# A change to a kernel

A Trainium2 kernel in Tile for eight cores. Each change is traced through the code before it is run; then its result is given, and at the end why.

## The inputs

From the reference program:

~~~python
kernel_name = 'mk_hybrid_d1_jaxref_r4_0f8b5d'
~~~

The reference program's inputs, by name, type and shape, before any split over the cores:

~~~text
L0_attn_a_x: bfloat16 [1, 2048, 512]
L0_attn_a_q_kernel: bfloat16 [512, 512]
L0_attn_a_k_kernel: bfloat16 [512, 128]
L0_attn_a_v_kernel: bfloat16 [512, 128]
L0_attn_a_out_kernel: bfloat16 [512, 512]
L0_attn_b_W_in: bfloat16 [512, 2096]
L0_attn_b_conv_w: bfloat16 [1056, 4]
L0_attn_b_conv_b: bfloat16 [1056]
L0_attn_b_A_log: bfloat16 [16]
L0_attn_b_D_skip: bfloat16 [16]
L0_attn_b_dt_bias: bfloat16 [16]
L0_attn_b_norm_w: bfloat16 [1024]
L0_attn_b_W_out: bfloat16 [1024, 512]
L0_ffn_gate_w: bfloat16 [1408, 512]
L0_ffn_up_w: bfloat16 [1408, 512]
L0_ffn_down_w: bfloat16 [512, 1408]
L0_ffn_gate_s: bfloat16 [1408]
L0_ffn_up_s: bfloat16 [1408]
L0_ffn_down_s: bfloat16 [512]
~~~

## The kernel

This version passes the check below. Parts that the changes do not touch are left out, as marked.

~~~python
import numpy as np
import concourse.bass as bass
from concourse import mybir
BF = mybir.dt.bfloat16
F32 = mybir.dt.float32
I32 = mybir.dt.int32
AF = mybir.ActivationFunctionType
ALU = mybir.AluOpType
AX = mybir.AxisListType
ALLCORES = ("core_a", "core_b", "hbm")
GRP = [list(range(8))]
NI = 11
def input_shard_spec():
    return {"L0_attn_a_x": (None, ALLCORES, None)}
def _tables():
    import ml_dtypes
    p = np.arange(128)
    ident = np.eye(128)
    t1 = (p[:, None] > p[None, :]).astype(np.float32)
    t2 = (p[:, None] <= p[None, :]).astype(np.float32)
    bd = ((p[:, None] // 16) == (np.arange(512)[None, :] // 64)).astype(np.float32)
    ones = np.ones((128, 128))
# ... lines 23 to 29 left out
    rope = np.concatenate([cos, sin], 1).astype(ml_dtypes.bfloat16)
# ... lines 31 to 38 left out
def kernel(tc, ins, outs):
    nc = tc.nc
    V, S, T, G = nc.vector, nc.scalar, nc.tensor, nc.gpsimd
# ... lines 42 to 49 left out
    with ExitStack() as es:
        P = es.enter_context(tc.sbuf_pool(name="pp", bufs=1))
        W = es.enter_context(tc.sbuf_pool(name="ww", bufs=2))
        def pt(shape, dt, name):
            return P.tile(shape, dt, name=name)
        def wt(shape, dt, name, bufs=None):
            return W.tile(shape, dt, name=name, tag=name, **({} if bufs is None else {"bufs": bufs}))
        P0P = tc.sbuf_pool(name="p0s", bufs=1)
        P0 = P0P.__enter__()
        def w0(shape, dt, name):
            return P0.tile(shape, dt, name=name, tag=name, bufs=2)
        def p0t(shape, dt, name):
            return P0.tile(shape, dt, name=name)
        S.preload_act_table_set("natural_log_exp_and_others")
        xt = pt([128, 2, 512], BF, "xt")
        xv = x_d[0].rearrange("(n p) c -> p n c", p=128)
        nc.sync.dma_start(out=xt[:, 0, :], in_=xv[:, 0, :])
        nc.scalar.dma_start(out=xt[:, 1, :], in_=xv[:, 1, :])
        cst = pt([128, 1024], BF, "cst")
        nc.scalar.dma_start(out=cst[:], in_=const_d[:, :])
# ... lines 70 to 73 left out
        bdm = cst[:, 512:1024]
        wqkv = p0t([128, 4, 768], BF, "wqkv")
        nc.sync.dma_start(out=wqkv[:, :, 512:640], in_=ins["L0_attn_a_k_kernel"].rearrange("(k p) n -> p k n", p=128))
        nc.scalar.dma_start(out=wqkv[:, :, 640:768], in_=ins["L0_attn_a_v_kernel"].rearrange("(k p) n -> p k n", p=128))
        rope = pt([128, 2, 64], BF, "rope")
        nc.sync.dma_start(out=rope[:], in_=rope_d[bass.ds(pid * 256, 256), :].rearrange("(n p) c -> p n c", p=128))
        nc.sync.dma_start(out=wqkv[:, :, 0:512], in_=ins["L0_attn_a_q_kernel"].rearrange("(k p) n -> p k n", p=128))
        x1 = pt([128, 2, 512], F32, "x1")
        x2 = pt([128, 2, 512], F32, "x2")
# ... lines 83 to 102 left out
        with nc.allow_non_contiguous_dma(reason="small parameter loads"):
# ... lines 104 to 112 left out
            nc.sync.dma_start(out=cw[:], in_=ins["L0_attn_b_conv_w"][0:1024, :].rearrange("(k p) w -> p k w", p=128))
            nc.sync.dma_start(out=cwB[:], in_=ins["L0_attn_b_conv_w"][1024:1040, :].unsqueeze(0).to_broadcast([8, 16, 4]))
            nc.sync.dma_start(out=cwC[:], in_=ins["L0_attn_b_conv_w"][1040:1056, :].unsqueeze(0).to_broadcast([8, 16, 4]))
            nc.sync.dma_start(out=cbr[:], in_=ins["L0_attn_b_conv_b"].rearrange("(o c) -> o c", o=1))
            nc.sync.dma_start(out=dtb[:], in_=ins["L0_attn_b_dt_bias"].rearrange("(o c) -> o c", o=1))
            nc.sync.dma_start(
                out=alog[:], in_=ins["L0_attn_b_A_log"].rearrange("(o c) -> o c", o=1).to_broadcast([128, 16])
            )
            for e in range(2):
                nc.sync.dma_start(
                    out=dsk[64 * e : 64 * e + 64, :],
                    in_=ins["L0_attn_b_D_skip"].rearrange("(k e) -> e k", e=2)[e : e + 1, :].to_broadcast([64, 8]),
                )
            nc.sync.dma_start(out=nw[:], in_=ins["L0_attn_b_norm_w"].rearrange("(k p) -> p k", p=128))
        eps = pt([128, 2], F32, "eps")
        V.memset(eps[:, 0:1], 1e-5)
        V.memset(eps[:, 1:2], 1e-6)
        def rsq_act(var, n, scale, eps_col, name):
            l = wt([128, n], F32, name + "_l")
            S.activation(l[:], var, AF.Ln, bias=eps[:, eps_col : eps_col + 1], scale=scale)
            r = wt([128, n], F32, name + "_r")
            S.activation(r[:], l[:], AF.Exp, scale=-0.5)
            return r
        def rsq_newton(var, eps_v, name):
            v = wt([128, 1], F32, name + "_v")
            V.tensor_scalar(v[:], var, eps_v, None, op0=ALU.add)
            yi = wt([128, 1], I32, name + "_i")
            V.tensor_scalar(yi[:], v[:].bitcast(I32), 1, None, op0=ALU.logical_shift_right)
            y = wt([128, 1], F32, name + "_y0")
            V.tensor_scalar(y[:].bitcast(I32), yi[:], -1, 1597463007, op0=ALU.mult, op1=ALU.add)
            hv = wt([128, 1], F32, name + "_hv")
            V.tensor_scalar(hv[:], v[:], -0.5, None, op0=ALU.mult)
            for it in range(3):
                a = wt([128, 1], F32, f"{name}_a{it}")
# ... lines 147 to 149 left out
                y = y2
            return y
        def layernorm_gen(src, dst, bank, fast=False, wait=0):
            st = wt([128, 6], F32, "bst")
            V.bn_stats(st[:], src)
            mv = wt([128, 2], F32, "bmv")
            V.bn_aggr(mv[:], st[:])
            if fast:
                r = rsq_act(mv[:, 1:2], 1, 1.0, 0, "lnr")
            else:
                r = rsq_newton(mv[:, 1:2], 1e-5, "lnn")
            xn = wt([128, 512], BF, "xn")
            V.tensor_scalar(xn[:], src, mv[:, 0:1], r[:], op0=ALU.subtract, op1=ALU.mult)
            for _ in range(wait):
                yield
            tp = bank(BF)
            for k in range(4):
                T.transpose(tp[:, 128 * k : 128 * k + 128], xn[:, 128 * k : 128 * k + 128], ident)
            V.tensor_copy(dst, tp[:, 0:512].rearrange("p (k t) -> p k t", k=4))
        def layernorm_T(src, dst, bank, fast=False):
            for _ in layernorm_gen(src, dst, bank, fast):
                pass
        def rsq(var, scale, eps_col, name):
            return rsq_act(var, 1, scale, eps_col, name)
        KVW = 256 + 2 * 136
        send = p0t([128, KVW], BF, "send")
        vsend = send[:, 256:KVW].rearrange("p (c g d) -> p c g d", c=2, g=4)
        V.memset(send[:, 256:KVW], 1.0)
        kv = pt([128, 8, KVW], BF, "kv")
        qT = pt([128, 2, 2, 4, 128], BF, "qT")
        PS = tc.psum_pool(name="p0", bufs=1)
        ps0 = PS.__enter__()
        def p0bank(dt=F32):
            return ps0.tile([128, 512] if dt == F32 else [128, 1024], dt, name="b0" if dt == F32 else "b016", tag="b0", bufs=3)
        with tc.manual_schedule(engines={mybir.EngineType.PE, mybir.EngineType.Activation}):
            xnT1 = p0t([128, 2, 4, 128], BF, "xnT1")
            pk = ps0.tile([128, 2, 256], F32, name="pk")
            pq = [ps0.tile([128, 512], F32, name=f"pq{h}") for h in range(2)]
            for h in range(2):
                layernorm_T(xt[:, h, :], xnT1[:, h], p0bank, fast=True)
                for k in range(4):
                    T.matmul(pk[:, h, :], lhsT=xnT1[:, h, k, :], rhs=wqkv[:, k, 512:768], start=(k == 0), stop=(k == 3))
            ssk = pt([128, 2], F32, "ssk")
            ssq = pt([128, 2], F32, "ssq")
            def rope_apply(src, r, h, nh, nm):
                b = w0([128, nh, 2, 16], BF, "b" + nm)
                S.activation(b[:].rearrange("p a b c -> p (a b c)"), src, AF.Copy)
                rr = w0([128, 64], BF, "rr" + nm)
                V.tensor_scalar(rr[:], rope[:, h, :], r, None, op0=ALU.mult)
                a = w0([128, nh, 32], BF, "a" + nm)
                bb = w0([128, nh, 2, 16], BF, "bb" + nm)
                V.tensor_tensor(a[:], b[:].rearrange("p a b c -> p a (b c)"), rr[:, 0:32].unsqueeze(1).to_broadcast([128, nh, 32]), op=ALU.mult)
                for e in range(2):
                    sb = rr[:, 32 + 16 * e : 48 + 16 * e].unsqueeze(1).to_broadcast([128, nh, 16])
                    V.tensor_tensor(bb[:, :, e, :], b[:, :, 1 - e, :], sb, op=ALU.mult)
                return a, bb
            for h in range(2):
                sq = w0([128, 128], BF, "sqk")
                S.activation(sq[:], pk[:, h, 0:128], AF.Square, accum_out=ssk[:, h : h + 1])
            rk = rsq_act(ssk[:], 2, 1.0 / 128, 1, "rmsk")
            for k in range(4):
                T.matmul(pq[0][:], lhsT=xnT1[:, 0, k, :], rhs=wqkv[:, k, 0:512], start=(k == 0), stop=(k == 3))
            pkt = p0bank()
            kb = P0.tile([128, 2, 4, 2, 16], BF, name="kb")
            V.tensor_copy(kb[:].rearrange("p h g b c -> p h (g b c)"), pk[:, :, 0:128])
            kr = P0.tile([128, 2, 64], BF, name="kr")
            V.tensor_tensor(kr[:], rope[:], rk[:].unsqueeze(2).to_broadcast([128, 2, 64]), op=ALU.mult)
            ka = P0.tile([128, 2, 4, 32], BF, name="ka")
            kbb = P0.tile([128, 2, 4, 2, 16], BF, name="kbb")
            V.tensor_tensor(ka[:], kb[:].rearrange("p h g b c -> p h g (b c)"), kr[:, :, 0:32].unsqueeze(2).to_broadcast([128, 2, 4, 32]), op=ALU.mult)
            for e in range(2):
                V.tensor_tensor(kbb[:, :, :, e, :], kb[:, :, :, 1 - e, :], kr[:, :, 32 + 16 * e : 48 + 16 * e].unsqueeze(2).to_broadcast([128, 2, 4, 16]), op=ALU.mult)
            kf = P0.tile([128, 2, 128], BF, name="kf")
            V.tensor_tensor(kf[:].rearrange("p h c -> p (h c)"), ka[:].rearrange("p h g d -> p (h g d)"), kbb[:].rearrange("p h g b c -> p (h g b c)"), op=ALU.add)
            for h in range(2):
                S.activation(vsend[:, h, :, 0:32], pk[:, h, 128:256].rearrange("p (g d) -> p g d", g=4), AF.Copy)
                for u in range(2):
                    T.matmul(
                        pkt[64 * h : 64 * h + 64, 128 * u : 128 * u + 128],
                        lhsT=kf[:, h, 64 * u : 64 * u + 64],
                        rhs=ident,
                        start=True,
                        stop=True,
                        tile_position=(0, 64 * h),
                        skip_group_check=True,
                    )
            V.tensor_copy(send[:, 0:256], pkt[:, 0:256])
            with tc.collective(replica_groups=GRP, shared_outs=[kv[:]], sems=1) as cc:
                (rs,) = cc.sems
                inc = cc.remote_dma_broadcast_einops(kv[:], send[:], remote_sem=rs, repeat="R p c -> S p R c")
                cc.wait_inc(rs, inc, acquire=[kv[:]])
            with nc.allow_non_contiguous_dma(reason="weight loads"):
                for w_, src in (
                    (wo, ins["L0_attn_a_out_kernel"].rearrange("(k p) n -> p k n", p=128)),
                    (win, ins["L0_attn_b_W_in"].rearrange("(k p) n -> p k n", p=128)),
                    (wout, ins["L0_attn_b_W_out"].rearrange("(k p) n -> p k n", p=128)),
                ):
                    G.tensor_copy(w_[0:1, 0, 0:1], kv[0:1, 0, 0:1])
                    nc.sync.dma_start(out=w_[:], in_=src)
            for k in range(4):
                T.matmul(pq[1][:], lhsT=xnT1[:, 1, k, :], rhs=wqkv[:, k, 0:512], start=(k == 0), stop=(k == 3))
            for h in range(2):
                sq = w0([128, 512], BF, "sqq")
                S.activation(sq[:], pq[h][:], AF.Square, accum_out=ssq[:, h : h + 1])
            rq = rsq_act(ssq[:], 2, 1.0 / 512, 1, "rmsq")
            for h in range(2):
                a, bb = rope_apply(pq[h][:], rq[:, h : h + 1], h, 16, "q")
                f = w0([128, 2, 4, 2, 32], BF, "fq")
                for u in range(2):
                    V.tensor_tensor(
                        f[:, u].rearrange("p j e d -> p e j d"),
                        a[:].rearrange("p (u e j) d -> p u e j d", u=2, e=2)[:, u],
                        bb[:].rearrange("p (u e j) b c -> p u e j (b c)", u=2, e=2)[:, u],
                        op=ALU.add,
                    )
                for u in range(2):
                    pt_ = p0bank()
                    for j in range(4):
                        for c in range(2):
                            T.matmul(
                                pt_[64 * c : 64 * c + 64, 128 * j : 128 * j + 128],
                                lhsT=f[:, u, j].rearrange("p e d -> p (e d)"),
                                rhs=ident,
                                start=True,
                                stop=True,
                                tile_position=(0, 64 * c),
                                skip_group_check=True,
                            )
                    V.tensor_copy(qT[:, h, u].rearrange("p j t -> p (j t)"), pt_[:])
            S.preload_act_table_set("exp_and_others")
        f32s = pt([128, 64], F32, "f32s")
        def f32copy(off, src, n):
            V.tensor_copy(f32s[:, off : off + n], src)
            return f32s[:, off : off + n]
        PS.__exit__(None, None, None)
        P0P.__exit__(None, None, None)
        LATE = es.enter_context(tc.sbuf_pool(name="late", bufs=1, reuse_waits="tile"))
        def lt_(shape, dt, name):
            return LATE.tile(shape, dt, name=name)
        diag = lt_([128, 8, 4, 128], BF, "diag")
        wsend = diag[:].rearrange("p k w t -> p (k w t)")[:, 0:3072].rearrange("p (a n c) -> p a n c", a=2, n=3)
        WA = [pt([128, 8, 3, 512], BF, f"WA{a}") for a in range(2)]
        def weights():
            gsf = f32copy(0, gs[:], 2)
            usf = f32copy(2, us[:], 2)
            dsf = f32copy(4, dsc[:], 4)
            for a in range(2):
                V.tensor_scalar(gw[:, a, :], gw[:, a, :], gsf[:, a : a + 1], None, op0=ALU.mult)
                V.tensor_scalar(uw[:, a, :], uw[:, a, :], usf[:, a : a + 1], None, op0=ALU.mult)
                for k in range(4):
                    V.tensor_scalar(dw[:, a, k, :], dw[:, a, k, :], dsf[:, k : k + 1], None, op0=ALU.mult)
                yield
                tp = mbank(BF)
                for k in range(4):
                    T.transpose(tp[:, 128 * k : 128 * k + 128], gw[:, a, 128 * k : 128 * k + 128], ident)
                    T.transpose(tp[:, 512 + 128 * k : 640 + 128 * k], uw[:, a, 128 * k : 128 * k + 128], ident)
                V.tensor_copy(wsend[:, a, 0:2, :].rearrange("p n c -> p (n c)"), tp[:])
                yield
                tp = mbank(BF)
                for k in range(4):
                    T.transpose(tp[:, 128 * k : 128 * k + 128], dw[:, a, k, :], ident)
                V.tensor_copy(wsend[:, a, 2, :], tp[:, 0:512])
                yield
                with tc.collective(replica_groups=GRP, shared_outs=[WA[a][:]], sems=1) as cc:
                    (rs,) = cc.sems
                    ov = WA[a][:].rearrange("p r n c -> p r (n c)")
                    inc = cc.remote_dma_broadcast_einops(ov, wsend[:, a].rearrange("p n c -> p (n c)"), remote_sem=rs, repeat="R p c -> S p R c")
                    cc.wait_inc(rs, inc, acquire=[WA[a][:]])
        def unit(n):
            return (0, n) if n < 8 else (1, n - 3)
        def gT(k, n):
            a, r = unit(n)
            return WA[a][:, r, 0, 128 * k : 128 * k + 128]
        def uT(k, n):
            a, r = unit(n)
            return WA[a][:, r, 1, 128 * k : 128 * k + 128]
        def dT(n):
            a, r = unit(n)
            return WA[a][:, r, 2, :]
        PSA = tc.psum_pool(name="pa", bufs=1)
        pa = PSA.__enter__()
        def mbank(dt=F32):
            if dt == F32:
                return pa.tile([128, 512], F32, name="mb", tag="mb")
            return pa.tile([128, 1024], BF, name="mb16", tag="mb")
        encT = pt([128, 2, 4, 128], BF, "encT")
        SC = float(1.0 / np.sqrt(np.float32(32.0)))
        pending = []
        def attention():
            def scores(h, u, r):
                sp = [pa.tile([128, 2, 512], F32, name="sp", tag="sp", bufs=3) for _ in range(2)]
                for c in range(2):
                    for e in range(2):
                        o = 64 * c + 32 * e
                        T.matmul(
                            sp[c][:, e, :],
                            lhsT=kv[o : o + 32, r, 128 * u : 128 * u + 128],
                            rhs=qT[o : o + 32, h, u].rearrange("p j t -> p (j t)"),
                            start=True,
                            stop=True,
                            tile_position=(o, 0),
                        )
                return sp
            steps = [(h, u, r) for h in range(2) for u in range(2) for r in range(8)]
            nxt = scores(*steps[0])
            for i, (h, u, r) in enumerate(steps):
                sp = nxt
                if r == 0:
                    acc = pa.tile([128, 8, 34], F32, name="acc", tag="acc")
                prs = []
                for c in range(2):
                    pr = wt([128, 2, 512], BF, "pr", bufs=4)
                    S.activation(pr[:], sp[c][:], AF.Exp, scale=SC)
                    prs.append(pr)
                if i + 1 < len(steps):
                    nxt = scores(*steps[i + 1])
                def pv(c, prs=prs, acc=acc, u=u, r=r):
                    for e in range(2):
                        for j in range(4):
                            o = 256 + 136 * c + 34 * (2 * u + e)
                            T.matmul(
                                acc[:, 4 * e + j, 0:33],
                                lhsT=prs[c][:, e, 128 * j : 128 * j + 128],
                                rhs=kv[:, r, o : o + 33],
                                start=(r == 0 and c == 0 and e == 0 and j == 0),
                                stop=(r == 7 and c == 1 and e == 1 and j == 3),
                                skip_group_check=True,
                            )
                pv(0)
                yield
                pv(1)
                if r == 7:
                    rcp = wt([128, 8], F32, "rcp")
                    V.reciprocal(rcp[:], acc[:, :, 32])
                    enc = wt([128, 8, 32], BF, "enc")
                    V.tensor_tensor(enc[:], acc[:, :, 0:32], rcp[:].unsqueeze(2).to_broadcast([128, 8, 32]), op=ALU.mult)
                    def finish(enc=enc, u=u, h=h):
                        tp = mbank(BF)
                        ev = enc[:].rearrange("p a b -> p (a b)")
                        for e in range(2):
                            T.transpose(tp[:, 128 * e : 128 * e + 128], ev[:, 128 * e : 128 * e + 128], ident)
                        V.tensor_copy(encT[:, h, 2 * u : 2 * u + 2, :], tp[:, 0:256].rearrange("p (e t) -> p e t", e=2))
                    pending.append(finish)
        A = pt([128, 16], F32, "A")
        winBC = pt([128, 4, 2, 8, 16], BF, "winBC")
        cbz = pt([128, 1280], BF, "cbz")
        dtz = pt([128, 16], BF, "dtz")
        diagB = lt_([128, 4, 128], BF, "diagB")
        diagC = lt_([128, 4, 128], BF, "diagC")
        diagD = lt_([128, 8, 128], BF, "diagD")
        zs = lt_([128, 8, 256], BF, "zs")
        xpre = lt_([128, 10, 259], BF, "xpre")
        cwf = pt([128, 40], F32, "cwf")
        bwz = lt_([128, 2, 2, 8, 128], BF, "bwz")
        def weights_b():
            G.memset(cbz[:], 0.0)
            G.memset(dtz[:], 0.0)
            G.tensor_copy(cbz[0:1, 0:1024], cbr[:, 0:1024])
            G.tensor_copy(dtz[0:1, :], dtb[:])
            for m in range(2):
                o = 2048 + 16 * m
                G.tensor_copy(winBC[:, :, m], win[:, :, o : o + 16].unsqueeze(2).to_broadcast([128, 4, 8, 16]))
                o = 1024 + 16 * m
                G.tensor_copy(
                    cbz[0:1, 1024 + 128 * m : 1152 + 128 * m].rearrange("p (a b) -> p a b", a=8),
                    cbr[:, o : o + 16].unsqueeze(1).to_broadcast([1, 8, 16]),
                )
            for c in range(2):
                G.memset(bwz[:, c], 0.0)
            yield
            G.tensor_copy(cwf[:, 0:32], cw[:].rearrange("p k w -> p (k w)"))
            G.tensor_copy(cwf[:, 32:36], cwB[:])
            G.tensor_copy(cwf[:, 36:40], cwC[:])
            for k in range(8):
                for w in range(4):
                    G.tensor_scalar(diag[:, k, w, :], ident, cwf[:, 4 * k + w : 4 * k + w + 1], None, op0=ALU.mult)
                yield
            for w in range(4):
                G.tensor_scalar(diagB[:, w, :], ident, cwf[:, 32 + w : 33 + w], None, op0=ALU.mult)
                G.tensor_scalar(diagC[:, w, :], ident, cwf[:, 36 + w : 37 + w], None, op0=ALU.mult)
            G.tensor_copy(f32s[:, 26:34], dsk[:])
            G.tensor_copy(f32s[:, 34:42], nw[:])
            dskf, nwf = f32s[:, 26:34], f32s[:, 34:42]
            yield
            for k in range(8):
                G.tensor_scalar(diagD[:, k, :], ident, dskf[:, k : k + 1], None, op0=ALU.mult)
                G.tensor_scalar(wout[:, k, :], wout[:, k, :], nwf[:, k : k + 1], None, op0=ALU.mult)
                yield
            al = wt([128, 16], F32, "al")
            G.tensor_scalar(al[:], alog[:], 87.0, None, op0=ALU.min)
            ae = wt([128, 16], F32, "ae")
            S.activation(ae[:], al[:], AF.Exp)
            G.tensor_scalar(A[:], ae[:], -1.0, None, op0=ALU.mult)
            yield
        x3 = x1
        xn3T = pt([128, 4, 259], BF, "xn3T")
        def ffn(xin, h, xout, bank, tanh=False, fast=False, split=False):
            xT = wt([128, 4, 128], BF, "fxT")
            yield from layernorm_gen(xin, xT[:], bank, fast=fast, wait=3 if tanh else 0)
            yield
            if not tanh and not split:
                S.preload_act_table_set("silu_and_others")
            hid = wt([128, NI, 128], BF, "hid")
            sg = wt([128, NI, 128], BF, "sg", bufs=1)
            step = 3 if tanh else 4
            for n0 in range(0, NI, step):
                n1 = min(NI, n0 + step)
# ... lines 457 to 462 left out
                sgv = sg[:, n0:n1, :].rearrange("p n t -> p (n t)")
                if tanh:
                    gb = wt([128, 384], BF, "gb")
                    V.tensor_copy(gb[:, 0:w], pg[:, 0:w])
                    yield
                    th = wt([128, 384], BF, "th")
                    S.activation(th[:, 0:w], gb[:, 0:w], AF.Tanh, scale=0.5)
                    hg_ = wt([128, 384], BF, "hgt")
                    V.tensor_scalar(hg_[:, 0:w], th[:, 0:w], 0.5, 0.5, op0=ALU.mult, op1=ALU.add)
                    V.tensor_tensor(sgv, hg_[:, 0:w], gb[:, 0:w], op=ALU.mult)
                else:
                    S.activation(sgv, pg[:, 0:w], AF.Silu)
                pu = bank()
                for n in range(n0, n1):
                    o = 128 * (n - n0)
                    for k in range(4):
                        T.matmul(pu[:, o : o + 128], lhsT=uT(k, n), rhs=xT[:, k, :], start=(k == 0), stop=(k == 3))
                V.tensor_tensor(hid[:, n0:n1, :].rearrange("p n t -> p (n t)"), sgv, pu[:, 0:w], op=ALU.mult)
                yield
            if not tanh and not split:
                S.preload_act_table_set("natural_log_exp_and_others")
            po = bank()
            for n in range(NI):
                T.matmul(po[:], lhsT=hid[:, n, :], rhs=dT(n), start=(n == 0), stop=(n == NI - 1))
                if tanh and n % 3 == 2:
                    yield True
            V.tensor_tensor(xout, xin, po[:], op=ALU.add)
            yield
        def chain1(h, bank, tanh=False):
            po = bank()
            for j in range(4):
                T.matmul(po[:], lhsT=encT[:, h, j, :], rhs=wo[:, j, :], start=(j == 0), stop=(j == 3))
                if tanh and j == 1:
                    yield True
            V.tensor_tensor(x1[:, h, :], xt[:, h, :], po[:], op=ALU.add)
            yield
            yield from ffn(x1[:, h, :], h, x2[:, h, :], bank, tanh=tanh, fast=not tanh)
            yield from layernorm_gen(x2[:, h, :], xn3T[:, :, 3 + 128 * h : 131 + 128 * h], bank, fast=not tanh, wait=3 if tanh else 0)
            yield
        def run(gen):
            for _ in gen:
                pass
        actorder = es.enter_context(tc.manual_schedule(engines={mybir.EngineType.Activation}))
        cur = [mbank]
        def anybank(dt=F32):
            return cur[0](dt)
        with tc.manual_schedule(engines={mybir.EngineType.PE}):
            holding = False
            side = weights()
            for i, _ in enumerate(attention()):
                if not holding:
                    while pending:
                        pending.pop(0)()
                if i == 8:
                    run(side)
                    run(weights_b())
                if i == 17:
                    side = chain1(0, anybank, tanh=True)
                if i != 16:
                    holding = bool(next(side, False))
            while holding:
                holding = bool(next(side, False))
            while pending:
                pending.pop(0)()
        PSA.__exit__(None, None, None)
        PSB = tc.psum_pool(name="pb", bufs=8)
        pb = PSB.__enter__()
        def bank(dt=F32):
            if dt == F32:
                return pb.tile([128, 512], F32, name="xb", tag="xb")
            return pb.tile([128, 1024], BF, name="xb16", tag="xb")
        cur[0] = bank
        if True:
            S.preload_act_table_set("natural_log_exp_and_others")
            hs = pt([128, 4, 3], BF, "hs")
            hg = pt([128, 9, 12], BF, "hg")
            V.memset(hg[:, 0, :], 0.0)
            xs = lt_([128, 10, 256], BF, "xs")
            xdt = lt_([128, 2, 1024], BF, "xdt")
            xT_ = lt_([128, 2, 1024], BF, "xT_")
            dtA = pt([128, 2, 16], BF, "dtA")
            dtR = pt([128, 2, 16, 16], BF, "dtR")
            ecum = pt([128, 2, 2, 128], BF, "ecum")
            cp = pt([128, 2, 2, 128], BF, "cp")
            tot = pt([128, 2, 2], F32, "tot")
            etot = pt([128, 2, 2], F32, "etot")
            S0 = pt([128, 2, 2, 64], F32, "S0")
            Mt = kv[:].rearrange("p r c -> p (r c)")[:, 0:4096].rearrange("p (c h t) -> p c h t", c=2, h=16)
            gath = win[:].rearrange("p k n -> p (k n)")[:, 0:8192].rearrange("p (r n c) -> p r n c", r=8, n=2)
            osend = encT[:].rearrange("p h k t -> p h (k t)")
            def inx(h, q):
                c0 = 3 + 128 * h
                px = bank()
                nm = 4 if q < 2 else 2
                for m in range(nm):
                    for k in range(4):
                        if q < 2:
                            o = 1024 + 128 * (4 * q + m)
                            lt = win[:, k, o : o + 128]
                        else:
                            lt = winBC[:, k, m].rearrange("p a b -> p (a b)")
                        T.matmul(px[:, 128 * m : 128 * m + 128], lhsT=lt, rhs=xn3T[:, k, c0 : c0 + 128], start=(k == 0), stop=(k == 3))
                V.tensor_copy(xpre[:, 4 * q : 4 * q + nm, c0 : c0 + 128], px[:, 0 : 128 * nm].rearrange("p (m t) -> p m t", m=nm))
            def inz(h, q):
                c0 = 3 + 128 * h
                pz = bank()
                for m in range(4):
                    n = 4 * q + m
                    for k in range(4):
                        T.matmul(pz[:, 128 * m : 128 * m + 128], lhsT=win[:, k, 128 * n : 128 * n + 128], rhs=xn3T[:, k, c0 : c0 + 128], start=(k == 0), stop=(k == 3))
                S.activation(zs[:, 4 * q : 4 * q + 4, 128 * h : 128 * h + 128], pz[:].rearrange("p (m t) -> p m t", m=4), AF.Silu)
            def conv(h, q):
                t0 = 128 * h
                pc = bank()
                nm = 4 if q < 2 else 2
                for i in range(nm):
                    m = 4 * q + i
                    o = 128 * i
                    for w in range(4):
                        dg = diag[:, m, w, :] if m < 8 else (diagB if m == 8 else diagC)[:, w, :]
                        T.matmul(pc[:, o : o + 128], lhsT=dg, rhs=xpre[:, m, t0 + w : t0 + w + 128], start=(w == 0), stop=False)
                    T.matmul(pc[:, o : o + 128], lhsT=cbz[:, 128 * m : 128 * m + 128], rhs=ones, start=False, stop=True)
                S.activation(xs[:, 4 * q : 4 * q + nm, t0 : t0 + 128], pc[:, 0 : 128 * nm].rearrange("p (m t) -> p m t", m=nm), AF.Silu)
            run(chain1(1, bank))
            run(side)
            V.tensor_copy(hs[:], xn3T[:, :, 256:259])
            with tc.collective(replica_groups=GRP, shared_outs=[hg[:, 1:9, :]], sems=1) as cc:
# ... lines 590 to 593 left out
            for c in range(2):
                for k in range(4):
                    T.matmul(pd[:, 16 * c : 16 * c + 16], lhsT=xn3T[:, k, 3 + 128 * c : 131 + 128 * c], rhs=win[:, k, 2080:2096], start=(k == 0), stop=False)
                T.matmul(pd[:, 16 * c : 16 * c + 16], lhsT=ones, rhs=dtz[:], start=False, stop=True)
            ab = wt([128, 32], F32, "ab")
            mx = wt([128, 32], F32, "mx")
            V.tensor_scalar(mx[:], pd[:, 0:32], 0.0, None, op0=ALU.max)
            V.scalar_tensor_tensor(ab[:], pd[:, 0:32], 0.0, mx[:], op0=ALU.min, op1=ALU.subtract)
            e1 = wt([128, 32], F32, "e1")
            S.activation(e1[:], ab[:], AF.Exp)
            l1 = wt([128, 32], F32, "l1")
            S.activation(l1[:], e1[:], AF.Ln, bias=1.0)
            dt = pt([128, 2, 16], F32, "dt")
            V.tensor_tensor(dt[:].rearrange("p c h -> p (c h)"), mx[:], l1[:], op=ALU.add)
            da = wt([128, 2, 16], F32, "da")
            V.tensor_tensor(da[:], dt[:], A[:].unsqueeze(1).to_broadcast([128, 2, 16]), op=ALU.mult)
            V.tensor_scalar(dtA[:], da[:], -104.0, None, op0=ALU.max)
            V.tensor_copy(dtR[:], dtA[:].unsqueeze(3).to_broadcast([128, 2, 16, 16]))
            for q in range(3):
                inx(1, q)
            pf = bank()
            T.matmul(pf[:, 0:32], lhsT=T1, rhs=dtA[:].rearrange("p c h -> p (c h)"), start=True, stop=True)
            ef = wt([128, 32], F32, "ef")
            S.activation(ef[:], pf[:, 0:32], AF.Exp)
            wv = pt([128, 2, 16], F32, "wv")
            V.tensor_tensor(wv[:].rearrange("p c h -> p (c h)"), ef[:], dt[:].rearrange("p c h -> p (c h)"), op=ALU.mult)
            pcu = bank()
            for c in range(2):
                for g in range(2):
                    o = 256 * c + 128 * g
                    T.matmul(pcu[:, o : o + 128], lhsT=dtR[:, c, 8 * g : 8 * g + 8, :].rearrange("p a b -> p (a b)"), rhs=T2, start=True, stop=True)
            S.activation(ecum[:].rearrange("p c g t -> p (c g t)"), pcu[:], AF.Exp)
            V.tensor_copy(tot[:], pcu[:].rearrange("p (c g t) -> p c g t", c=2, g=2)[:, :, :, 127])
            S.activation(etot[:], tot[:], AF.Exp)
            def decay(c, q):
                t1s = wt([128, 4, 128], BF, "t1s")
                V.tensor_tensor(t1s[:], T1.unsqueeze(1).to_broadcast([128, 4, 128]), dtA[:, c, 4 * q : 4 * q + 4].unsqueeze(2).to_broadcast([128, 4, 128]), op=ALU.mult)
                pl = bank()
                for m in range(4):
                    T.matmul(pl[:, 128 * m : 128 * m + 128], lhsT=t1s[:, m, :], rhs=T2, start=True, stop=True)
                S.activation(Mt[:, c, 4 * q : 4 * q + 4, :].rearrange("p m t -> p (m t)"), pl[:], AF.Exp)
            for q in range(3):
# ... lines 636 to 642 left out
            for m in range(10):
                for k in range(4):
                    if m < 8:
                        o = 1024 + 128 * m
                        lt = win[:, k, o : o + 128]
                    else:
                        lt = winBC[:, k, m - 8].rearrange("p a b -> p (a b)")
                    T.matmul(ph[:, 4 * m : 4 * m + 3], lhsT=lt, rhs=halo[:, 3 * k : 3 * k + 3], start=(k == 0), stop=(k == 3))
            V.tensor_copy(xpre[:, :, 0:3], ph[:, 0:40].rearrange("p (m f) -> p m f", m=10)[:, :, 0:3])
            S.preload_act_table_set("silu_and_others")
            def chunk_state(c):
# ... lines 654 to 658 left out
                for g in range(2):
                    dst = bwz[:, c, g].rearrange("p h m -> p (h m)")
                    dst = bass.AP(dst.tensor, dst.offset, [list(dst.ap[0]), [144, 8], [1, 16]])
                    V.tensor_tensor(dst, bt[:].unsqueeze(1).to_broadcast([128, 8, 16]), wv[:, c, 8 * g : 8 * g + 8].unsqueeze(2).to_broadcast([128, 8, 16]), op=ALU.mult)
                tp = bank(BF)
                for k in range(8):
# ... lines 665 to 671 left out
            def chunk_mask(c):
                tsl = slice(128 * c, 128 * c + 128)
                hq = "p (h q) -> p h q"
                V.tensor_tensor(xdt[:, c, :].rearrange(hq, h=16), xT_[:, c, :].rearrange(hq, h=16), dt[:, c].unsqueeze(2).to_broadcast([128, 16, 64]), op=ALU.mult)
                pg = bank()
                T.matmul(pg[:, 0:128], lhsT=xs[0:16, 8, tsl], rhs=xs[0:16, 9, tsl], start=True, stop=True)
                gm = wt([128, 128], BF, "gm")
                V.tensor_tensor(gm[:], pg[:, 0:128], T2, op=ALU.mult)
                V.tensor_tensor(cp[:, c], ecum[:, c], xs[:, 9, tsl].unsqueeze(1).to_broadcast([128, 2, 128]), op=ALU.mult)
                for q in range(4):
                    V.tensor_tensor(Mt[:, c, 4 * q : 4 * q + 4, :], Mt[:, c, 4 * q : 4 * q + 4, :], gm[:].unsqueeze(1).to_broadcast([128, 4, 128]), op=ALU.mult)
# ... lines 683 to 734 left out
            H = pt([128, 2, 2, 64], BF, "H")
# ... lines 736 to 784 left out
~~~

## The check

Each version is built for the chip and then run in the instruction-level simulator with its race detector on. The run must end, and the outputs must be finite and agree with the reference within bounds. A version can fail by a data race, a semaphore race, a deadlock, NaN or inf, wrong values, a read of memory that it has not written, or a refusal by the build. The simulator fills memory that was never written with NaN and refuses most reads of bytes that still belong to an earlier tile. Tile gives a tile its slot at its first write; tiles of one tag take their slots in the order in which the code first writes them, while other ready work may be reordered; a deadlock over slots is found when the kernel is built. The race detector takes semaphore waits and drains, with what follows from them, as order. Queue order serves between TensorE's matmuls and transposes, except in the row-tile case below; on another engine it does not order a compute instruction's write after an earlier compute instruction's read, whatever the distance. It also counts as data races, when nothing orders them, two engines on one PSUM bank and 32-partition quadrant, reads included; two matmuls from different row tiles of one tiling mode into one bank and quadrant; and two Pool instructions in which different Q7 cores both read or both write the same 16 partitions, the cores being counted from each operand's start partition. A wait on an engine's compute instruction covers its earlier compute instructions. Most reads of SBUF or PSUM bytes last written under another tensor's name are refused, padding included.

## Change 1, to the kernel above

~~~diff
--- before.py
+++ after.py
@@ -177,39 +177,38 @@
         V.memset(send[:, 256:KVW], 1.0)
         kv = pt([128, 8, KVW], BF, "kv")
         qT = pt([128, 2, 2, 4, 128], BF, "qT")
-        PS = tc.psum_pool(name="p0", bufs=1)
-        ps0 = PS.__enter__()
-        def p0bank(dt=F32):
-            return ps0.tile([128, 512] if dt == F32 else [128, 1024], dt, name="b0" if dt == F32 else "b016", tag="b0", bufs=3)
+        PSA = tc.psum_pool(name="pa", bufs=1)
+        pa = PSA.__enter__()
+        def sptile():
+            return pa.tile([128, 2, 512], F32, name="sp", tag="sp", bufs=3)
+        def mbank(dt=F32):
+            if dt == F32:
+                return pa.tile([128, 512], F32, name="mb", tag="mb")
+            return pa.tile([128, 1024], BF, name="mb16", tag="mb")
         with tc.manual_schedule(engines={mybir.EngineType.PE, mybir.EngineType.Activation}):
             xnT1 = p0t([128, 2, 4, 128], BF, "xnT1")
-            pk = ps0.tile([128, 2, 256], F32, name="pk")
-            pq = [ps0.tile([128, 512], F32, name=f"pq{h}") for h in range(2)]
+            spa, spb, spc = sptile(), sptile(), sptile()
+            pk = spa[:, 0, :].rearrange("p (h c) -> p h c", h=2)
+            pkt = spa[:, 1, :]
+            pq = [spc[:, h, :] for h in range(2)]
+            tps = [spb[:, h, :].bitcast(BF) for h in range(2)]
+            lns = [layernorm_gen(xt[:, h, :], xnT1[:, h], lambda dt, h=h: tps[h], fast=True, wait=1) for h in range(2)]
             for h in range(2):
-                layernorm_T(xt[:, h, :], xnT1[:, h], p0bank, fast=True)
+                next(lns[h])
+            for h in range(2):
+                for _ in lns[h]:
+                    pass
+            for h in range(2):
                 for k in range(4):
                     T.matmul(pk[:, h, :], lhsT=xnT1[:, h, k, :], rhs=wqkv[:, k, 512:768], start=(k == 0), stop=(k == 3))
             ssk = pt([128, 2], F32, "ssk")
             ssq = pt([128, 2], F32, "ssq")
-            def rope_apply(src, r, h, nh, nm):
-                b = w0([128, nh, 2, 16], BF, "b" + nm)
-                S.activation(b[:].rearrange("p a b c -> p (a b c)"), src, AF.Copy)
-                rr = w0([128, 64], BF, "rr" + nm)
-                V.tensor_scalar(rr[:], rope[:, h, :], r, None, op0=ALU.mult)
-                a = w0([128, nh, 32], BF, "a" + nm)
-                bb = w0([128, nh, 2, 16], BF, "bb" + nm)
-                V.tensor_tensor(a[:], b[:].rearrange("p a b c -> p a (b c)"), rr[:, 0:32].unsqueeze(1).to_broadcast([128, nh, 32]), op=ALU.mult)
-                for e in range(2):
-                    sb = rr[:, 32 + 16 * e : 48 + 16 * e].unsqueeze(1).to_broadcast([128, nh, 16])
-                    V.tensor_tensor(bb[:, :, e, :], b[:, :, 1 - e, :], sb, op=ALU.mult)
-                return a, bb
             for h in range(2):
                 sq = w0([128, 128], BF, "sqk")
                 S.activation(sq[:], pk[:, h, 0:128], AF.Square, accum_out=ssk[:, h : h + 1])
             rk = rsq_act(ssk[:], 2, 1.0 / 128, 1, "rmsk")
             for k in range(4):
-                T.matmul(pq[0][:], lhsT=xnT1[:, 0, k, :], rhs=wqkv[:, k, 0:512], start=(k == 0), stop=(k == 3))
-            pkt = p0bank()
+                T.matmul(pq[0], lhsT=xnT1[:, 0, k, :], rhs=wqkv[:, k, 0:512], start=(k == 0), stop=(k == 3))
             kb = P0.tile([128, 2, 4, 2, 16], BF, name="kb")
             V.tensor_copy(kb[:].rearrange("p h g b c -> p h (g b c)"), pk[:, :, 0:128])
             kr = P0.tile([128, 2, 64], BF, name="kr")
@@ -247,14 +246,23 @@
                     G.tensor_copy(w_[0:1, 0, 0:1], kv[0:1, 0, 0:1])
                     nc.sync.dma_start(out=w_[:], in_=src)
             for k in range(4):
-                T.matmul(pq[1][:], lhsT=xnT1[:, 1, k, :], rhs=wqkv[:, k, 0:512], start=(k == 0), stop=(k == 3))
-            for h in range(2):
+                T.matmul(pq[1], lhsT=xnT1[:, 1, k, :], rhs=wqkv[:, k, 0:512], start=(k == 0), stop=(k == 3))
+            def q_start(h):
                 sq = w0([128, 512], BF, "sqq")
-                S.activation(sq[:], pq[h][:], AF.Square, accum_out=ssq[:, h : h + 1])
-            rq = rsq_act(ssq[:], 2, 1.0 / 512, 1, "rmsq")
-            for h in range(2):
-                a, bb = rope_apply(pq[h][:], rq[:, h : h + 1], h, 16, "q")
-                f = w0([128, 2, 4, 2, 32], BF, "fq")
+                S.activation(sq[:], pq[h], AF.Square, accum_out=ssq[:, h : h + 1])
+                rq = rsq_act(ssq[:, h : h + 1], 1, 1.0 / 512, 1, "rmsq")
+                b = w0([128, 16, 2, 16], BF, "bq")
+                S.activation(b[:].rearrange("p a b c -> p (a b c)"), pq[h], AF.Copy)
+                return b, rq
+            def q_finish(h, b, rq):
+                rr = w0([128, 64], BF, "rrq")
+                V.tensor_scalar(rr[:], rope[:, h, :], rq[:], None, op0=ALU.mult)
+                a = w0([128, 16, 32], BF, "aq")
+                bb = w0([128, 16, 2, 16], BF, "bbq")
+                V.tensor_tensor(a[:], b[:].rearrange("p a b c -> p a (b c)"), rr[:, 0:32].unsqueeze(1).to_broadcast([128, 16, 32]), op=ALU.mult)
+                for e in range(2):
+                    V.tensor_tensor(bb[:, :, e, :], b[:, :, 1 - e, :], rr[:, 32 + 16 * e : 48 + 16 * e].unsqueeze(1).to_broadcast([128, 16, 16]), op=ALU.mult)
+                f = pt([128, 2, 4, 2, 32], BF, f"fq{h}")
                 for u in range(2):
                     V.tensor_tensor(
                         f[:, u].rearrange("p j e d -> p e j d"),
@@ -262,8 +270,9 @@
                         bb[:].rearrange("p (u e j) b c -> p u e j (b c)", u=2, e=2)[:, u],
                         op=ALU.add,
                     )
+                yield
                 for u in range(2):
-                    pt_ = p0bank()
+                    pt_ = mbank()
                     for j in range(4):
                         for c in range(2):
                             T.matmul(
@@ -276,12 +285,17 @@
                                 skip_group_check=True,
                             )
                     V.tensor_copy(qT[:, h, u].rearrange("p j t -> p (j t)"), pt_[:])
+                    yield
+            q0 = q_start(0)
+            for _ in q_finish(0, *q0):
+                pass
+            q1 = q_finish(1, *q_start(1))
+            next(q1)
             S.preload_act_table_set("exp_and_others")
         f32s = pt([128, 64], F32, "f32s")
         def f32copy(off, src, n):
             V.tensor_copy(f32s[:, off : off + n], src)
             return f32s[:, off : off + n]
-        PS.__exit__(None, None, None)
         P0P.__exit__(None, None, None)
         LATE = es.enter_context(tc.sbuf_pool(name="late", bufs=1, reuse_waits="tile"))
         def lt_(shape, dt, name):
@@ -326,18 +340,12 @@
         def dT(n):
             a, r = unit(n)
             return WA[a][:, r, 2, :]
-        PSA = tc.psum_pool(name="pa", bufs=1)
-        pa = PSA.__enter__()
-        def mbank(dt=F32):
-            if dt == F32:
-                return pa.tile([128, 512], F32, name="mb", tag="mb")
-            return pa.tile([128, 1024], BF, name="mb16", tag="mb")
         encT = pt([128, 2, 4, 128], BF, "encT")
         SC = float(1.0 / np.sqrt(np.float32(32.0)))
         pending = []
         def attention():
             def scores(h, u, r):
-                sp = [pa.tile([128, 2, 512], F32, name="sp", tag="sp", bufs=3) for _ in range(2)]
+                sp = [sptile() for _ in range(2)]
                 for c in range(2):
                     for e in range(2):
                         o = 64 * c + 32 * e
@@ -508,22 +516,21 @@
             return cur[0](dt)
         with tc.manual_schedule(engines={mybir.EngineType.PE}):
             holding = False
-            side = weights()
+            def first_side():
+                yield from q1
+                yield from weights()
+            side = first_side()
             for i, _ in enumerate(attention()):
                 if not holding:
                     while pending:
                         pending.pop(0)()
-                if i == 8:
+                if i == 13:
                     run(side)
                     run(weights_b())
                 if i == 17:
                     side = chain1(0, anybank, tanh=True)
                 if i != 16:
                     holding = bool(next(side, False))
-            while holding:
-                holding = bool(next(side, False))
-            while pending:
-                pending.pop(0)()
         PSA.__exit__(None, None, None)
         PSB = tc.psum_pool(name="pb", bufs=8)
         pb = PSB.__enter__()
~~~

### Trace

1. The diff, hunk by hunk.
   - Hunk 1: pool `p0` is removed. `pa` opens early with tags `sp` (3 slots of 2 banks) and `mb` (1 bank). `pk`, `pkt`, `pq` and `tps` become views of three `sp` tiles. The two layernorms are interleaved, and `rope_apply` goes.
   - Hunk 2: `q_start`/`q_finish` replace the paired q code. `rmsq` becomes one column wide, and `f` moves to the persistent pool as `fq0`, `fq1`.
   - Hunk 3: `pt_` uses `mbank()`, and a yield is added after the fused add and after each `u`.
   - Hunk 4: q half 0 is completed, q half 1 is stopped at its first yield, and the `PS` exit is removed.
   - Hunk 5: the later `PSA`/`mbank` definitions are removed, and `scores` calls `sptile()`.
   - Hunk 6: `first_side` chains `q1` and `weights`, the trigger `i == 8` becomes `i == 13`, and both `while` loops after the attention loop are removed.

2. PSUM space. `sp` takes 3 x 2 = 6 banks, `mb` 1, and `acc` (128 x 8 x 34 fp32 = 1088 B) 1. The total is 8 of 8 banks. It fits.

3. Do the views have legal shapes?
   - `spa[:, 0, :]` is 512 fp32, one 2 KiB bank. The rearrange with h=2 gives [128, 2, 256], so `pk[:, h, :]` is 256 columns.
   - `pkt` is the second bank of `spa`.
   - `pq[h]` is one bank of `spc`.
   - `spb[:, h, :].bitcast(BF)` is [128, 1024] bf16, and the transposes fill 0:512 of it in even, aligned runs.
   - `lambda dt, h=h: tps[h]` is called as `bank(BF)`, so it matches.

   All reads go through the same tensor that was written. Nothing is wrong here.

4. Does a `start` clear a live partial sum? The Trainium skill's PSUM page says that a first matmul clears the written bits of its whole bank on the quadrants it touches. `pk` h=0 finishes k=3 before h=1 starts in the same bank. `pkt` is in another bank, and its groups are single matmuls with start and stop both set. Each `pq` half has its own bank. No open group is cut.

5. Can the interleaved layernorms run out of slots? `wait=1` stops each generator after `xn`. Tags `bst`, `bmv`, `lnr_l`, `lnr_r` and `xn` have bufs=2 and two live tiles each. They fit exactly, and the Activation order is Ln, Exp, Ln, Exp.

6. Does q half 1 outlive its pool? At `next(q1)` the lines up to the fused add have run. They include the last reads of `b`, `rr`, `a` and `bb`, all in `P0`. After the yield only `f` (`pt`), `ident`, `mbank` and `qT` are used, and none of them is in `P0`. `fq0` and `fq1` add 1024 B each to `pp`. The total cannot be formed from the printed lines.

7. Is `qT[:, 1]` ready in time? The i=0 trip runs u=0, i=1 runs u=1, and i=2 ends `q1` and runs the first scaling of `weights`. `scores` for step 16 is traced at i=15, after both copies. Each `mb` tile is copied by VectorE before the next tile is written, so the single slot turns over.

8. Does the move to i=13 break the `wsend`/`diag` alias? `weights` continues with transposes at i=3 and i=4. The first collective and the second scaling fall at i=5, the transposes for a=1 at i=6 and i=7, and the second collective at i=8. The generator is then exhausted. `weights_b` writes `diag` at i=13, after all reads of `wsend` in code order, and Tile tracks that on the tensor. This closes.

9. What did the removed loops do? `attention` has 2 x 2 x 8 = 32 steps, i=0..31. Each step runs `pv(0)`, yields, and on resumption runs `pv(1)`. When r == 7 it then executes `pending.append(finish)`.
   - Step 7 is appended on resumption for i=8 and popped in the body at i=8.
   - Step 15 is appended for i=16 and popped at i=16, since `holding` is False after i=15.
   - Step 23 (h=1, u=0) is appended for i=24 and popped at i=24, provided that `holding` is False.
   - Step 31 (h=1, u=1) is appended when the generator is resumed after its last yield. The generator then ends, so the `for` body does not run again.

   The only drain for that entry was `while pending: pending.pop(0)()` after the loop, now removed.

10. Does a later line drain it? Every line from the end of the loop to `run(chain1(1, bank))` is printed, among them the `PSA` exit, the `PSB` pool, the tile declarations, and the definitions of `inx`, `inz` and `conv`. None of them touches `pending`. `run(side)` runs `chain1(0)`, which does not either.

11. What is then unwritten? The lost `finish` has h=1, u=1 and would write `encT[:, 1, 2:4, :]`. No other printed line writes those bytes before `chain1(1, bank)`. There `T.matmul(po[:], lhsT=encT[:, h, j, :], ...)` with h=1 reads j=0..3. j=0 and j=1 were written by step 23's `finish`, while j=2 and j=3 were never written. `encT` is a `pt` tile, created once, so its name has no earlier contents. The first such read is j=2.

12. Where does `side` stand when the loop ends? With the printed yields:
    - i=17 yields True after j=1, and i=18 ends the projection.
    - i=19..21 are the three layernorm waits, and i=22 the transposes.
    - i=23..30 are four blocks of two yields, n0 = 0, 3, 6, 9.
    - i=31 opens `po = bank()` in `mb`, runs n=0..2, and yields True.

    At i=24 `holding` is False, as step 9 required. Lines 457 to 462 in `ffn` are left out, so this count rests on the printed yields.

    The removed `while holding` loop would have finished `po` inside `pa`. Now `PSA` exits with `po` half accumulated, and `run(side)` resumes after `chain1(1)` and still writes that tile, while `pb` spans all eight banks. `cur[0] = bank` does not help, because `po` was already taken. This is a second fault: an access to a tile of a closed pool, or slots waiting on its late release.

13. Weighing. Hunks 1 to 5 hold together. Removing the two loops loses the last `finish` on every schedule, and `chain1(1)` then reads half of `encT[:, 1]` that nobody wrote. The stranded `po` may surface earlier as a refusal or a deadlock at build, but that depends on how the builder treats a tile used after its pool's exit. The forecast is a read of never-written memory, with NaN from the same bytes as its alternative face.

Verdict before the run: it reads memory that it has not written, or goes out of bounds (chance of passing: 3 in 100).

### Result

The version read memory that it had not written, or went out of bounds.

~~~text
concourse.bass_interp.WorkerFailure: Worker process crashed during simulation: 1 (exit code 1), 2 (exit code 1), 3 (exit code 1), 4 (exit code 1), 5 (exit code 1), 6 (exit code 1), 7 (exit code 1), 8 (exit code 1)
Worker 1 raised RuntimeError: Attempt to read data for sbuf tensor encT_327 (id: 73) accessed memory that's uninitialized
(The other workers' errors are in this exception's `raised`, and on stderr.)
~~~

## Trying a fix

Steps 9 to 11 found it: `encT_327` is `encT`, whose `[:, 1, 2:4, :]` only the undrained last `finish` writes. The other numbers are tool ids, worker numbers and exit codes. Both removed `while` loops return before `PSA` exits; the first ends step 12's stranded `po`.

~~~diff
--- before.py
+++ after.py
@@ -532,4 +532,8 @@
                 if i != 16:
                     holding = bool(next(side, False))
+            while holding:
+                holding = bool(next(side, False))
+            while pending:
+                pending.pop(0)()
         PSA.__exit__(None, None, None)
         PSB = tc.psum_pool(name="pb", bufs=8)
~~~

After i=31 the first loop runs `po` to n=10 and its add, freeing `mb`; the second then transposes into `mb` and fills `encT[:, 1, 2:4, :]` before `chain1(1, bank)`. No tile or bank is added, and from i=17 on the order is that of the passing kernel. The failing version already built. What remains is a race or wrong value from the early `pa` views or the delayed q half, hidden by the crash; steps 3 to 8 make that unlikely. Chance of passing: 90 in 100.

The patched version passed the check.

The run confirms that draining before `PSA` exits is enough; the patched version was not run on a chip. It cures the fault, giving up only the loops' removal; neither loop was tested alone. The second need not return before `PSA` exits: it could follow `cur[0] = bank` with `tp = anybank(BF)`. "No tile" is false: `finish` adds one, in an existing slot. "only" is shown just up to `chain1(1, bank)`: `osend` views `encT` too, and its uses lie in left-out lines.

## Why change 1 failed

The deciding rule, that a matmul's read of unwritten SBUF bytes is refused, comes from the message, the matmul and the missing write from the code. Before the change, `while pending: pending.pop(0)()` after the loop protected the read, because it ran after the generator's last append. A chip would be harmed too: it would multiply whatever SBUF held there into `x1[:, 1, :]`.

The trace in hindsight. The forecast was right, and steps 9 to 11 decided it.

Step 2 is false at "`acc` (128 x 8 x 34 fp32 = 1088 B)": 8 x 34 x 4 = 1088 B is per partition, without the factor 128; one bank still holds it. Step 1 puts the yield after each `u` in hunk 3, but the diff adds it in hunk 4; nothing rests on this. Step 5 is false at "two live tiles each": in code order each generator's `bst`, `bmv`, `lnr_l` and `lnr_r` have had their last read when it stops at its yield, so only `xn` has two live tiles; the tags still fit.

Recounted, the side reaches n=0..2 at i=31 with `holding` False at i=24, so the count in step 12 stands. It rests in part on left-out lines of `ffn`, as it said. Step 13's doubt is settled in part: neither the build nor a slot deadlock stopped the stranded `po` before this read. What it would have done afterwards is not shown, since the patched version ends `po` before `PSA` exits.

To carry over. When a drain after a generator-driven loop is removed, check what the generator appends on its final resumption, and what a side generator still holds when its PSUM pool closes.
